# A change to a kernel

A Trainium2 kernel in raw Bass. Each change is traced through the code before it is run; then its result is given, and at the end why.

## The inputs

From the reference program:

~~~python
kernel_name = 'mk_early_fusion_d2_tok_img256_r4_ecc6dc'
~~~

The reference program's inputs, by name, type and shape:

~~~text
x: float32 [8, 1, 1024, 64]
txt: float32 [8, 32, 64]
L0_tok_d_gamma_batched: float32 [1024, 1024]
L0_tok_Wq: float32 [64, 64]
L0_tok_bq: float32 [64]
L0_tok_Wk: float32 [64, 64]
L0_tok_bk: float32 [64]
L0_tok_Wv: float32 [64, 64]
L0_tok_bv: float32 [64]
L0_tok_Wo: float32 [64, 64]
L0_tok_bo: float32 [64]
L0_tok_prelu_a: float32 []
L0_attn_qkv_w: float32 [64, 192]
L0_attn_qkv_b: float32 [192]
L0_attn_proj_w: float32 [64, 64]
L0_attn_proj_b: float32 [64]
L0_attn_rpb_table: float32 [127, 8]
L0_ffn_gate_w: float32 [64, 16]
L0_ffn_gate_b: float32 [16]
L0_ffn_w1: float32 [16, 64, 128]
L0_ffn_b1: float32 [16, 128]
L0_ffn_w2: float32 [16, 128, 64]
L0_ffn_b2: float32 [16, 64]
L0_ffn_gamma: float32 [64]
L0_ffn_beta: float32 [64]
L1_attn_Wq: float32 [64, 64]
L1_attn_Wkv: float32 [128, 64]
L1_attn_Wproj: float32 [64, 64]
L1_attn_bproj: float32 [64]
L1_ffn_ln1_w: float32 [64]
L1_ffn_ln2_w: float32 [64]
L1_ffn_wq: float32 [64, 64]
L1_ffn_wk: float32 [32, 64]
L1_ffn_wv: float32 [32, 64]
L1_ffn_wo: float32 [64, 64]
L1_ffn_router_w: float32 [8, 64]
L1_ffn_w1: float32 [8, 170, 64]
L1_ffn_w2: float32 [8, 64, 170]
L1_ffn_w3: float32 [8, 170, 64]
~~~

## The kernel

This version passes the check below. Parts that the changes do not touch are left out, as marked.

~~~python
from contextlib import ExitStack
import numpy as np
import concourse.bass as bass
from concourse import mybir
F32 = mybir.dt.float32
BF16 = mybir.dt.bfloat16
U32 = mybir.dt.uint32
ALU = mybir.AluOpType
ACT = mybir.ActivationFunctionType
AX = mybir.AxisListType
P = 128
B = 8
TX = 1024
TT = 32
N = TX + TT
C = 64
NT = 9
FULL = 8
NPAD = NT * P
BANK = 512
TH = N // 3
LN_EPS = 1e-5
RMS_EPS = 1e-6
ENGINES = ("sp", "pool", "pe", "act", "dve")
class Names:
    def __init__(self, nc, ctx, const, stage):
        self.nc, self.ctx, self.const, self.stage = nc, ctx, const, stage
        self.side = ("left", "right")[const["building"] % 2]
    def sb(self, name, shape, dt=F32):
        return self.ctx.enter_context(self.nc.sbuf_tensor(f"{self.stage}_{name}", shape, dt, side=self.side))
    def sems(self, *names):
        held, made = self.const["held"][self.const["building"]]
        new = [held.enter_context(self.nc.semaphore(f"{self.stage}_{n}")) for n in names]
        made.extend(new)
        return new
    def pool_dma(self, const, n):
        return [const["ctx"].enter_context(self.nc.semaphore(f"{self.stage}_pool_dma{i}")) for i in range(n)]
# ... lines 38 to 88 left out
def apart(eng, const):
    eng.sem_inc(const["passed"], 1)
def build_constants(nc, const):
    with ExitStack() as ctx:
        zeroed, made = (const["ctx"].enter_context(nc.semaphore(n)) for n in ("cst_zeroed", "cst_made"))
# ... lines 94 to 103 left out
def at_least(eng, sem, value):
    if not isinstance(value, int) or value > 0:
        eng.wait_ge(sem, value)
def by_two(eng, step):
    step(0, 0, True, False)
    for it in range(0, (B - 2) // 2):
        for u in range(2):
            step(it * 2 + (1 + u), (1 + u) % 2, False, False)
    step(B - 1, (B - 1) % 2, False, True)
# ... lines 113 to 118 left out
def arrived(eng, sems, b, par, n=1):
    eng.wait_ge(sems[par], (b // 2 + 1) * 16 * n if isinstance(b, int) else (b - par) * 8 * n + 16 * n)
def token_mix(nc, a, const, ps, h_out):
# ... lines 122 to 125 left out
    ACC, SIDE = (2, 3), (5, 6, 7)
    QK_BANK, V_BANK = (7, 5, 6, 7), 5
    with ExitStack() as ctx:
        nm = Names(nc, ctx, const, "mix")
# ... lines 130 to 166 left out
        S = dict(zip(names, nm.sems(*names)))
# ... lines 168 to 225 left out
                pool.tensor_tensor(xs[:, :, 2, :], xrest[:, :, :], xs[:, :, 1, :], ALU.subtract).then_inc(S["low_made"], 1)
# ... lines 227 to 255 left out
            def values(b, par):
                pe.wait_ge(S["qrest_made"], b * 4 + 2)
                for t in range(nt):
                    for n, (w, xx) in enumerate(((wA, x1), (wB, x1), (wC, x2))):
                        mm = pe.matmul(ps[:, V_BANK, t * C:(t + 1) * C], xx[:, t * P:(t + 1) * P], w[:, V0:V0 + C],
                                       start=n == 0, stop=n == 2)
                mm.then_inc(S["v_mm"], 1)
# ... lines 263 to 291 left out
            def step(b, par, first, last):
                for n in range(NS):
                    scores(b, par, n + 2, last)
                    if n % 2:
                        weigh(b, par, n // 2)
                    beside(b, par, first, last, n, end_parts, front_parts)
# ... lines 298 to 354 left out
            def step(b, par, first, last):
                if not first:
                    end(b - 1, 1 - par)
                    end_rows(b - 1, 1 - par)
                if not last:
                    front(b + 1, 1 - par)
# ... lines 361 to 397 left out
            def values(b, par):
                dve.wait_ge(S["v_mm"], b + 1)
                dve.tensor_tensor(v[:, par, :, :], ps[:, V_BANK, :].rearrange("p (t c) -> p t c", c=C),
                                  bv[:, :].unsqueeze(1).broadcast_to([P, nt, C]), ALU.add).then_inc(S["v_made"], 1)
# ... lines 402 to 410 left out
            def step(b, par, first, last):
                for n in range(NS):
                    dve.wait_ge(S["s_mm"], b * NS + n + 1)
                    at_least(dve, S["pv_mm"], b * nt + n // 2 - 1)
                    dve.tensor_tensor(g[:, n % 4, :], ps[:, n % 2, :], gamT[:, n // 2, (n % 2) * BANK:(n % 2 + 1) * BANK],
                                      ALU.mult).then_inc(S["g_made"], 1)
                    beside(b, par, first, last, n, end_parts, front_parts)
# ... lines 418 to 438 left out
    var_made, root_made, rstd_made = sems
# ... lines 440 to 442 left out
def heads_prep(nc, a, const, ps, h_in, qt_d, kt_d, qs_d, v_d, vt_d):
    H, D = 8, 8
    R = 64
    with ExitStack() as ctx:
        nm = Names(nc, ctx, const, "pre")
        h = nm.sb("h", [P, 2, NT, C])
        bst = nm.sb("bst", [P, NT, 6])
        stats = nm.sb("stats", [P, NT, 2])
        var = nm.sb("var", [P, NT])
        sq = nm.sb("sq", [P, NT])
        rstd = nm.sb("rstd", [P, NT])
        xn = nm.sb("xn", [P, NT, C])
        xT = nm.sb("xT", [C + 1, NPAD])
        w = nm.sb("w", [C + 1, 3 * C])
        qs = nm.sb("qs", [P, NT, H * R], BF16)
        ks = nm.sb("ks", [P, NT, H * R], BF16)
        rest = nm.sb("rest", [P, 5, 2, 2 * C])
        qT = nm.sb("qT", [P, 4, N], BF16)
        kT = nm.sb("kT", [P, 4, N], BF16)
        v = nm.sb("v", [P, 2, NT, H, 32])
        vt = nm.sb("vt", [64, H, 32])
# ... lines 464 to 473 left out
        v_out = nm.sems("v_out0", "v_out1")
# ... lines 475 to 479 left out
        def parts(x, m, slot0, n, step=1):
# ... lines 481 to 600 left out
            def root(b):
                act.wait_ge(var_made, b + 1)
                act.activation(sq[:, :], var[:, :], ACT.Sqrt).then_inc(root_made, 1)
# ... lines 604 to 649 left out
        def _(dve):
# ... lines 651 to 694 left out
            def step(b, par, first, last):
                if not last:
                    norm(b + 1, 1 - par)
                for m in range(NB):
# ... lines 699 to 702 left out
                    for s, (x, has) in enumerate(((qs, 0), (ks, 1))):
                        at_least(dve, low_made, (b - 1) * 2 * NB + 2 * m + s + 1)
                        got = ps[:, 3 + m, 0:n * 3 * C].rearrange("p (t c) -> p t c", c=3 * C)[:, :, s * C:(s + 1) * C]
# ... lines 706 to 746 left out
def attend(nc, a, const, ps, stage, causal, qt_d, kt_d, v_d, vt_d, o_d, corner=None):
# ... lines 748 to 752 left out
    D = 16 if causal else 8
    DV = D + 1
    groups, maxes = third_groups(causal), max_chunks(causal)
    NG, NC, NM = len(groups), sum(len(g) for _, g in groups), len(maxes)
    RING, MRING = 8, 3
    first_chunk = [0]
    for _, g in groups:
# ... lines 760 to 762 left out
    with ExitStack() as ctx:
        nm = Names(nc, ctx, const, stage)
        QW = 2 if causal else 1
        qT = nm.sb("qT", [P, U, 2, N], BF16)
        kT = nm.sb("kT", [P, U, N], BF16)
        ms = nm.sb("ms", [P, NT, QW * P], BF16)
        v = nm.sb("v", [P, U, NT, 2, 32])
        vt = nm.sb("vt", [64, U, 2, 32])
# ... lines 771 to 815 left out
        def _(sp):
# ... lines 817 to 820 left out
            def load(it, u):
                bi, pp = pair_of(it, u)
# ... lines 823 to 825 left out
                heads = [(qT[:, u, :, :], q_in.rearrange("b w p n -> p (b w) n"))] if causal else \
# ... lines 827 to 841 left out
        def _(pool):
# ... lines 843 to 854 left out
            def step(it):
                for u in range(U):
                    pool.wait_ge(o_cp, (it * U + u + 1) * 3)
                    for g in range(4):
                        s, par = g // 2, g % 2
                        bi, pp = pair_of(it, u)
                        r = (2 * pp + s) * DV
                        dst = o_d[bi, par, r:r + DV, :].rearrange("b p n -> (b p) n")
                        pool.dma_start(dst, o[32 * g:32 * g + DV, u % 2, :]).then_inc(stored[u % 2], 16)
# ... lines 864 to 866 left out
        def _(pe):
            enter(pe, const, "pe")
            pe.wait_ge(mask_set if causal else cor_hi, 2 if causal else 3)
            eye = const["eye16"]
            def ring_free(pos, k, last):
                kind, ahead, n = side[pos - MRING]
# ... lines 873 to 906 left out
            def side_step(it, u, pos, last):
                kind, ahead, n = side[pos]
# ... lines 909 to 956 left out
            def values(it, u, g):
# ... lines 958 to 975 left out
            def step(it, last):
                for u in range(U):
                    for g in range(NG):
                        if u == 0 and g == 0:
                            pe.wait_ge(t_cp, (it * U + 1) * QT)
                            scores(it, 0, 0, last)
                        if g + 1 < NG:
                            scores(it, u, g + 1, last)
                        elif u + 1 < U:
                            pe.wait_ge(t_cp, (it * U + u + 2) * QT)
                            scores(it, u + 1, 0, last)
                        values(it, u, g)
# ... lines 988 to 1083 left out
            def step(it, last):
                for u in range(U - 1 if last else U):
                    make(it * U + u + 1, (u + 1) % U)
# ... lines 1087 to 1092 left out
def attend_heads(nc, a, const, ps, qt_d, kt_d, qs_d, v_d, vt_d, o_d, corner):
# ... lines 1094 to 1097 left out
    D = 8
    DV = D + 1
    QT, MRING, PRING = 2, 3, 4
# ... lines 1101 to 1115 left out
    with ExitStack() as ctx:
        nm = Names(nc, ctx, const, stage)
        qT = nm.sb("qT", [P, U, N], BF16)
        qm = nm.sb("qm", [P, 2, N], BF16)
        qs = nm.sb("qs", [P, U, NT, P], BF16)
        kT = nm.sb("kT", [P, U, N], BF16)
# ... lines 1122 to 1124 left out
        vt = nm.sb("vt", [64, U, 2, 32])
# ... lines 1126 to 1154 left out
        def _(sp):
            enter(sp, const, "sp")
            first_loads(sp, const)
            def load(it, u):
                if u == 0:
                    arrived_heads(sp, it)
                bi = bass.ds(it, 1)
# ... lines 1162 to 1179 left out
        def _(pool):
# ... lines 1181 to 1184 left out
            def step(it):
                for u in range(U):
                    pool.wait_ge(o_cp, (it * U + u + 1) * 3)
                    for g in range(4):
                        s, par = g // 2, g % 2
                        r = (2 * u + s) * DV
                        dst = o_d[bass.ds(it, 1), par, r:r + DV, :].rearrange("b p n -> (b p) n")
                        pool.dma_start(dst, o[32 * g:32 * g + DV, u % 2, :]).then_inc(stored[u % 2], 16)
# ... lines 1193 to 1195 left out
        def _(pe):
            enter(pe, const, "pe")
            pe.wait_ge(cor_hi, 3)
            eye = const["eye16"]
            def ring_free(pos, k, last):
                kind, ahead, n = side[pos - MRING]
# ... lines 1202 to 1209 left out
            def max_scores(m, u):
                kind, s, j, c = maxes[m]
# ... lines 1212 to 1237 left out
            def side_step(it, u, pos, last):
                kind, ahead, n = side[pos]
# ... lines 1240 to 1282 left out
            def values(it, u, g):
# ... lines 1284 to 1301 left out
            def step(it, last):
                for u in range(U):
                    for g in range(NG):
                        if u == 0 and g == 0:
                            pe.wait_ge(t_cp, (it * U + 1) * QT)
                            scores(it, 0, 0, last)
                        if g + 1 < NG:
                            scores(it, u, g + 1, last)
                        elif u + 1 < U:
                            pe.wait_ge(t_cp, (it * U + u + 2) * QT)
                            scores(it, u + 1, 0, last)
                        values(it, u, g)
# ... lines 1314 to 1405 left out
            def step(it, last):
                for u in range(U - 1 if last else U):
                    make(it * U + u + 1, (u + 1) % U)
# ... lines 1409 to 1414 left out
def project(nc, a, const, ps, stage, heads, D, o_d, w_in_d, bias_d, res_d, h_out, least=None):
    NO = o_d.shape[1]
    DV = D + 1
    HR = heads * DV
    with ExitStack() as ctx:
        nm = Names(nc, ctx, const, stage)
# ... lines 1421 to 1441 left out
        S = dict(zip(names, nm.sems(*names)))
# ... lines 1443 to 1458 left out
        def _(sp):
# ... lines 1460 to 1466 left out
            def load_rows(b, par):
                bi = bass.ds(b, 1)
# ... lines 1469 to 1471 left out
            def store(b):
                bi = bass.ds(b, 1)
# ... lines 1474 to 1505 left out
                pool.tensor_tensor(xs[:, par, :, 2, :], arest[:, :, :], xs[:, par, :, 1, :], ALU.subtract).then_inc(S["low_made"], 1)
# ... lines 1507 to 1513 left out
            def step(b, par, first, last):
                rest(b, par)
                if not first:
                    back(b - 1, 1 - par)
                low(b, par)
# ... lines 1519 to 1556 left out
            def step(b, par, first, last):
                if not first:
                    stacks(b - 1, 1 - par)
                if not last:
                    front(b + 1, 1 - par)
                if not first:
                    back(b - 1, 1 - par)
# ... lines 1564 to 1587 left out
            def step(b, par, first, last):
                hi(b, par)
                if not first:
                    back(b - 1, 1 - par)
                mid(b, par)
# ... lines 1593 to 1601 left out
        def _(dve):
# ... lines 1603 to 1610 left out
            def front(b, par):
                dve.wait_ge(S["ot_mm"], b + 1)
                for i, (t0, t1) in enumerate(SPAN):
                    n = rows(t0)
                    got = ps[0:n, t0 // 7, (t0 % 7) * HR:(t0 % 7 + t1 - t0) * HR].rearrange("p (a d) -> p a d", d=DV)
# ... lines 1616 to 1622 left out
                for i, (t0, t1) in enumerate(SPAN):
                    n = rows(t0)
                    got = ps[0:n, t0 // 7, (t0 % 7) * HR:(t0 % 7 + t1 - t0) * HR].rearrange("p (a d) -> p a d", d=DV)
# ... lines 1626 to 1642 left out
            def step(b, par, first, last):
                if not last:
                    add_parts(b + 1, 1 - par)
                    front(b + 1, 1 - par)
                if not first:
                    back(b - 1, 1 - par)
# ... lines 1649 to 1660 left out
MT = 6
# ... lines 1662 to 1664 left out
def moe(nc, a, const, ps, stage, relu, E, h_in, outer, h_out, gate_w, gate_b, norm_w, w1_d, b1_d, w3_d, w2_d, b2_d,
# ... lines 1666 to 1682 left out
    with ExitStack() as ctx:
        nm = Names(nc, ctx, const, stage)
# ... lines 1685 to 1698 left out
        stats = nm.sb("stats", [P, MT, 2])
        var = nm.sb("var", [P, MT])
        sq = nm.sb("sq", [P, MT])
        rstd = nm.sb("rstd", [P, MT])
        cen = nm.sb("cen", [P, MT, C])
        xn = nm.sb("xn", [P, 2, MT, C])
# ... lines 1705 to 1741 left out
        S = dict(zip(names, nm.sems(*names)))
        h_sem = nm.sems("h_in0", "h_in1")
        block = const["block"]
        WB, SIDE, ACC = 4, 6, 7
# ... lines 1746 to 1814 left out
            def step(k, par, first, last):
                if not last and not (isinstance(k, int) and k == MK - 2):
                    sp.wait_ge(S["xn_made"], k + 1)
                    load(k + 2, par)
                if k == MK - 1:
                    ahead(sp, const)
                end_rows(k)
                if not first:
                    store(k - 1)
# ... lines 1824 to 1855 left out
            def step(k, par, first, last):
                for n in range(NH):
                    beside(k, par, first, last, n, end_parts, ())
# ... lines 1859 to 1945 left out
            def step(k, par, first, last):
                for n in range(NH):
                    two, one = over(k, par, n + 2, last), over(k, par, n + 1, last)
                    if two:
                        up1(two)
                    if one:
                        spread(one)
                        if not relu:
                            up3(one)
                    down(k, par, n)
                    beside(k, par, first, last, n, end_parts, route_parts)
# ... lines 1957 to 1972 left out
        def _(act):
            enter(act, const, "act")
            def root(j, par):
                act.wait_ge(S["var_made"], j + 1)
                act.activation(sq[:, :], var[:, :], ACT.Sqrt).then_inc(S["root_made"], 1)
# ... lines 1978 to 1995 left out
            def step(k, par, first, last):
                for n in range(NH):
                    m, r = hr(n), (par * NH + n) % RING
                    act.wait_ge(S["z_mm"], k * NH + n + 1)
                    at_least(act, S["g_made" if relu else "sw_made"], k * NH + n - RING + 1)
                    if relu:
                        zb = 2 * r
                        act.activation(act1[0:m, r, :, :], ps[0:m, zb:zb + 2, 0:EN], ACT.Relu, bias=b1[0:m, n:n + 1])\
                            .then_inc(S["act_made"], 1)
                    else:
                        act.activation(act1[0:m, r, :, :], ps[0:m, 0:2, 0:EN], ACT.Silu).then_inc(S["act_made"], 1)
                    beside(k, par, first, last, n, end_parts, route_parts)
# ... lines 2008 to 2014 left out
        def _(dve):
            enter(dve, const, "dve")
            def made(j, name):
                dve.wait_ge(S[name], j + 1)
# ... lines 2019 to 2048 left out
                    dve.tensor_tensor(xn[:, par, :, :], cen[:, :, :], scale, ALU.mult).then_inc(S["xn_made"], 1)
# ... lines 2050 to 2054 left out
            def top_(j, par):
                made(j, "lg_mm")
                got = ps[:, SIDE, 0:MT * E].rearrange("p (t e) -> p t e", e=E)
# ... lines 2058 to 2118 left out
            def add(j, par):
# ... lines 2120 to 2139 left out
                dve.tensor_scalar(var2[:, :], stats2[:, :, 1], LN_EPS, None, ALU.add).then_inc(S["var2_made"], 1)
# ... lines 2141 to 2196 left out
def linear_attn(nc, a, const, ps, h_in, o_d):
    H, D = 8, 8
    DV = D + 1
    with ExitStack() as ctx:
        nm = Names(nc, ctx, const, "lin")
        h = nm.sb("h", [P, 2, NT, C])
        bst = nm.sb("bst", [P, NT, 6])
        stats = nm.sb("stats", [P, NT, 2])
        var = nm.sb("var", [P, NT])
        sq = nm.sb("sq", [P, NT])
        rstd = nm.sb("rstd", [P, NT])
        xn = nm.sb("xn", [P, NT, C])
        xT = nm.sb("xT", [C, N])
# ... lines 2210 to 2224 left out
        S = dict(zip(names, nm.sems(*names)))
# ... lines 2226 to 2237 left out
        def _(sp):
# ... lines 2239 to 2241 left out
            def load(b, par):
                arrived_rows(sp, b)
                bi = bass.ds(b, 1)
                sp.dma_start(h[:, par, 0:FULL, :], h_b[bi, 0:TX, :].rearrange("b (t p) c -> p (b t) c", p=P)).then_inc(h_sem[par], 16)
                sp.dma_start(h[0:TT, par, FULL, :], h_b[bi, TX:N, :].rearrange("b n c -> (b n) c")).then_inc(h_sem[par], 16)
            def step(b, par, ahead):
                if ahead:
                    sp.wait_ge(S["xn_made"], (b + 1) * NT)
                    load(b + 2, par)
# ... lines 2251 to 2263 left out
        def _(pe):
# ... lines 2265 to 2275 left out
            def step(b, par, first, last):
# ... lines 2277 to 2286 left out
                for j in range(3):
                    pe.matmul(ps[0:C, j, 0:TH], wq[:, :], xT[:, j * TH:(j + 1) * TH], start=True, stop=True)\
# ... lines 2289 to 2303 left out
            by_two(pe, step)
        @block.scalar
        def _(act):
            enter(act, const, "act")
            def root(b):
                act.wait_ge(S["var_made"], b + 1)
                act.activation(sq[:, :], var[:, :], ACT.Sqrt).then_inc(S["root_made"], 1)
            def copy_turned(b):
                at_least(act, S["q_mm"], b * 3)
                for c in range(3):
                    n = min(4 * P, N - 4 * c * P)
                    act.wait_ge(S["xt_mm"], b * 3 + c + 1)
                    act.activation(xT[:, 4 * c * P:4 * c * P + n], ps[0:C, 3 + c, 0:n], ACT.Identity)\
                        .then_inc(S["xt_cp"], 1)
            def step(b, par, first, last):
                if not last:
                    root(b + 1)
                at_least(act, S["cx_mm"], b)
                for c, (t0, t1) in enumerate(TILES):
                    n = rows(t0)
                    act.wait_ge(S["kneg_made"], b * 3 + c + 1)
                    act.activation(va[0:n, t0:t1, 0:C],
                                   ps[0:n, 3 + c, 0:(t1 - t0) * P].rearrange("p (t c) -> p t c", c=P)[:, :, C:P],
                                   ACT.Identity).then_inc(S["va_made"], 1)
                    act.activation(kexp[0:n, t0:t1, :], kneg[0:n, t0:t1, :], ACT.Exp).then_inc(S["kexp_made"], 1)
# ... lines 2329 to 2337 left out
            root(0)
            copy_turned(0)
            by_two(act, step)
        @block.vector
        def _(dve):
            enter(dve, const, "dve")
            def made(k, name):
                dve.wait_ge(S[name], k + 1)
            def measure(b, par):
                arrived(dve, h_sem, b, par, 2)
                for t in range(NT):
                    st = dve.bn_stats(bst[:, t, :], h[:, par, t, :])
                st.then_inc(S["st_made"], 1)
                made(b, "st_made")
                apart(dve, const)
                for t in range(NT):
                    st = dve.bn_aggr(stats[:, t, :], bst[:, t, :])
                st.then_inc(S["agg_made"], 1)
                made(b, "agg_made")
                dve.tensor_scalar(var[:, :], stats[:, :, 1], LN_EPS, None, ALU.add).then_inc(S["var_made"], 1)
            def norm(b, par):
                made(b, "root_made")
                dve.reciprocal(rstd[:, :], sq[:, :]).then_inc(S["rstd_made"], 1)
                made(b, "rstd_made")
                at_least(dve, S["xt_mm"], b * 3)
                for t in range(NT):
                    dve.tensor_scalar(xn[:, t, :], h[:, par, t, :], stats[:, t, 0:1], rstd[:, t:t + 1], ALU.subtract,
                                      ALU.mult).then_inc(S["xn_made"], 1)
            def step(b, par, first, last):
                if not last:
                    measure(b + 1, 1 - par)
                for c, (t0, t1) in enumerate(TILES):
                    n = rows(t0)
                    dve.wait_ge(S["kv_mm"], b * 3 + c + 1)
                    k = ps[0:n, 3 + c, 0:(t1 - t0) * P].rearrange("p (t c) -> p t c", c=P)[:, :, 0:C]
                    dve.tensor_scalar(kneg[0:n, t0:t1, :], k, 0.0, None, ALU.min).then_inc(S["kneg_made"], 1)
# ... lines 2374 to 2376 left out
                for c, (t0, t1) in enumerate(TILES):
                    n = rows(t0)
                    k = ps[0:n, 3 + c, 0:(t1 - t0) * P].rearrange("p (t c) -> p t c", c=P)[:, :, 0:C]
                    dve.wait_ge(S["kexp_made"], b * 3 + c + 1)
                    dve.scalar_tensor_tensor(kf[0:n, t0:t1, :], k, 0.0, kexp[0:n, t0:t1, :], ALU.max, ALU.add)\
# ... lines 2382 to 2386 left out
                for j in range(3):
                    dve.wait_ge(S["qexp_made"], b * 3 + j + 1)
                    dve.scalar_tensor_tensor(qf[:, j * TH:(j + 1) * TH], ps[0:C, j, 0:TH], 0.0,
                                             qexp[:, j * TH:(j + 1) * TH], ALU.max, ALU.add).then_inc(S["qf_made"], 1)
                made(b, "cx_mm")
                dve.tensor_tensor(cb[:, :, 0:D], ps[0:C, 6, 0:C].rearrange("c (h d) -> c h d", d=D), block_of[:, :, 0:D],
                                  ALU.mult).then_inc(S["cb_made"], 1)
                dve.tensor_tensor(cb[:, :, D], ps[0:C, 6, C:C + 1].broadcast_to([C, H]), block_of[:, :, D], ALU.mult)\
                    .then_inc(S["cb_made"], 1)
            measure(0, 0)
            norm(0, 0)
            by_two(dve, step)
# ... lines 2399 to 2401 left out
def causal_prep(nc, a, const, ps, h_in, u_d, qt_d, kt_d, v_d, vt_d):
    HQ, HK, D = 4, 2, 16
    HR = HQ + HK
    with ExitStack() as ctx:
        nm = Names(nc, ctx, const, "cpr")
        h = nm.sb("h", [P, 2, NT, C])
        bst = nm.sb("bst", [P, NT, 6])
        stats = nm.sb("stats", [P, NT, 2])
        var = nm.sb("var", [P, 2, NT])
# ... lines 2411 to 2418 stand in the diff
        w = nm.sb("w", [C, 2 * C])
        cos = nm.sb("cos", [P, NT, D])
        sin = nm.sb("sin", [P, NT, D])
        straight = nm.sb("straight", [P, NT, HR, D])
        turned = nm.sb("turned", [P, NT, HR, D])
        rq = nm.sb("rq", [P, NT, HQ, D])
        rk = nm.sb("rk", [P, NT, HK, D])
        dq = nm.sb("dq", [P, NT * HQ, D])
# ... lines 2427 to 2447 stand in the diff
        def fetch(sp):
            for dst, src in ((w[:, :], a["L1_ffn_wqkvT"]), (nw[:, :], a["L1_ffn_ln1_w"].rearrange("(o c) -> o c", o=1)
                                                            .broadcast_to([P, C])),
                             (cos[:, :, :], a["rope_cos"]), (sin[:, :, :], a["rope_sin"])):
                sp.dma_start(dst, src).then_inc(S["w_in"], 16)
        yield fetch
        arrived_rows = const["ready"]
        @block.sync
        def _(sp):
# ... lines 2457 to 2459 left out
            def load(b, par):
                arrived_rows(sp, b)
                bi = bass.ds(b, 1)
                sp.dma_start(h[:, par, 0:FULL, :], h_b[bi, 0:TX, :].rearrange("b (t p) c -> p (b t) c", p=P)).then_inc(h_sem[par], 16)
                for r in (0, TT):
                    sp.dma_start(h[r:r + TT, par, FULL, :], h_b[bi, TX:N, :].rearrange("b n c -> (b n) c")).then_inc(h_sem[par], 16)
            def step(b, par, more):
                bi = bass.ds(b, 1)
                if b == B - 1:
                    ahead(sp, const)
# ... lines 2470 to 2480 stand in the diff
        @block.gpsimd
        def _(pool):
            enter(pool, const, "pool")
            pool.memset(h[:, :, FULL, :], 0.0).then_inc(S["zeroed"], 1)
            pool.memset(qs[:, :, :, :], 0.0).then_inc(S["zeroed"], 1)
            pool.memset(ks[:, :, :, :], 0.0).then_inc(S["zeroed"], 1)
            pool.memset(v[:, :, :, :, :], 0.0).then_inc(S["zeroed"], 1)
            pool.wait_ge(S["zeroed"], 5)
            pool.memset(v[:, :, :, :, D:D + 1], 1.0).then_inc(S["ones_set"], 1)
            pool.memset(ks[:, :, :, 6 * D:6 * D + 3], 1.0).then_inc(S["ones_set"], 1)
            tidy(pool, const)
            def step(b, par, first, last):
                bi = bass.ds(b, 1)
                pool.wait_ge(S["u_made"], b * NT + NT)
                pool.dma_start(u_b[bi, 0:TX, :].rearrange("b (t p) c -> p (b t) c", p=P), u[:, par, 0:FULL, :]).then_inc(u_out[par], 16)
                pool.dma_start(u_b[bi, TX:N, :].rearrange("b n c -> (b n) c"), u[0:TT, par, FULL, :]).then_inc(u_out[par], 16)
                pool.wait_ge(S["vt_made"], b * 4 + 4)
                pool.wait_ge(S["v_made"], b * 6 + 6)
                for k in range(HK):
                    pool.dma_start(v_d[bi, k].rearrange("b p (t s d) -> (b p) t s d", s=2, d=32), v[:, k, :, :, :])\
                        .then_inc(S["v_out"], 16)
                pool.dma_start(vt_d[bi].rearrange("b p n -> (b p) n"), vt[:, :, :, :].rearrange("p k s d -> p (k s d)"))\
                    .then_inc(S["v_out"], 16)
            by_two(pool, step)
        @block.tensor
        def _(pe):
# ... lines 2507 to 2541 stand in the diff
            def root(b):
                act.wait_ge(S["var_made"], b + 1)
                act.activation(sq[:, 0, :], var[:, 0, :], ACT.Sqrt).then_inc(S["root_made"], 1)
            def root2(b):
                act.wait_ge(S["var2_made"], b + 1)
# ... lines 2547 to 2593 stand in the diff
            def made(k, name):
                dve.wait_ge(S[name], k + 1)
            dve.memset(vt[:, :, :, :], 0.0).then_inc(S["zeroed"], 1)
            dve.wait_ge(S["zeroed"], 5)
            for s in range(2):
                dve.memset(vt[s * TT:(s + 1) * TT, :, s, D:D + 1], 1.0)
            dve.wait_ge(S["w_in"], 64)
            dve.tensor_scalar(w[:, 0:C], w[:, 0:C], 0.25, None, ALU.mult).then_inc(S["w_scaled"], 1)
            dve.wait_ge(S["ones_set"], 2)
            def measure(b, par):
# ... lines 2604 to 2607 left out
                made(b, "st_made")
                apart(dve, const)
                for t in range(NT):
                    st = dve.bn_aggr(stats[:, t, :], bst[:, t, :])
                st.then_inc(S["agg_made"], 1)
                made(b, "agg_made")
                dve.tensor_scalar(var[:, 0, :], stats[:, :, 1], LN_EPS, None, ALU.add).then_inc(S["var_made"], 1)
            def norm1(b, par):
                made(b, "root_made")
                dve.reciprocal(rstd[:, 0, :], sq[:, 0, :]).then_inc(S["rstd_made"], 1)
                made(b, "rstd_made")
                if not (isinstance(b, int) and b < 2):
                    dve.wait_ge(u_out[par], (b - par) * 16)
# ... lines 2621 to 2634 stand in the diff
                for t in range(NT):
# ... lines 2636 to 2648 stand in the diff
                    for lo, hi in ((0, half), (half, 0)):
                        dve.tensor_tensor(turned[:, t0:t1, :, lo:lo + half], got[:, :, :, hi:hi + half],
                                          sin[:, t0:t1, lo:lo + half].unsqueeze(2).broadcast_to([P, n, HR, half]), ALU.mult)\
                            .then_inc(S["tu_rope"], 1)
                    dve.wait_ge(S["st_rope"], b * 3 + c + 1)
                    dve.wait_ge(S["tu_rope"], b * 6 + 2 * c + 2)
                    for x, h0, h1 in ((rq, 0, HQ), (rk, HQ, HR)):
# ... lines 2656 to 2662 stand in the diff
                    dve.tensor_tensor(y[:, :, :], flat[i], slots(x, slot, 1)[:, :, 0, :], ALU.subtract)\
                        .then_inc(S["rest_made"], 1)
                for i, (x, y, has, slot) in enumerate(((qs, dq, 3, 5), (ks, dk, 2, 0))):
# ... lines 2666 to 2689 stand in the diff
def _rope(n, d):
    inv = 1.0 / 10000.0 ** (np.arange(0, d, 2, dtype=np.float32) / d)
    f = np.outer(np.arange(n, dtype=np.float32), inv)
    emb = np.concatenate([f, f], axis=-1)
    cos, sin = np.cos(emb).astype(np.float32), np.sin(emb).astype(np.float32)
    sin[:, :d // 2] *= -1
    out = np.zeros((2, NT * P, d), np.float32)
    out[0, :n], out[1, :n] = cos, sin
# ... lines 2698 to 2739 left out
def program(nc, a, out):
    with ExitStack() as ctx:
        ps = ctx.enter_context(nc.psum_tensor("ps", [P, 8, BANK], F32))
        const = {
            "eye": ctx.enter_context(nc.sbuf_tensor("eye", [P, P], F32)),
            "eye16": ctx.enter_context(nc.sbuf_tensor("eye16", [P, P], BF16)),
            "ctx": ctx,
            "passed": ctx.enter_context(nc.semaphore("passed")),
            "tidied": ctx.enter_context(nc.semaphore("tidied")),
            "done": {x: ctx.enter_context(nc.semaphore(f"done_{x}")) for x in ENGINES},
            "held": {}, "fetch": {}, "ready": None, "building": 0, "no": 0,
        }
        def dram(name, shape, dt=F32):
            return nc.dram_tensor(name, shape, dt, kind="Internal").ap()
        hid = [dram(f"hidden_{i}", [B * N, C]) for i in range(5)]
        qt_d = dram("qt_d", [B, 4, P, N], BF16)
        kt_d = dram("kt_d", [B, 4, P, N], BF16)
# ... lines 2757 to 2768 left out
        stages = (
            token_mix(nc, a, const, ps, hid[0]),
            heads_prep(nc, a, const, ps, hid[0], qt_d, kt_d, qs_d, v_d, vt_d),
            attend_heads(nc, a, const, ps, qt_d, kt_d, qs_d, v_d, vt_d, o_d, a["corner"]),
# ... lines 2773 to 2783 left out
        def build(no):
# ... lines 2785 to 2787 left out
            if const["fetch"][no] is None:
# ... lines 2789 to 2817 left out
~~~

## The check

Each version is built for the chip and then run in the instruction-level simulator with its race detector on. The run must end, and the outputs must be finite and agree with the reference within bounds. A version can fail by a data race, a semaphore race, a deadlock, NaN or inf, wrong values, a read of memory that it has not written, or a refusal by the build. The simulator fills memory that was never written with NaN and refuses most reads of bytes that still belong to an earlier tile.

## Change 1, to the kernel above

~~~diff
--- before.py
+++ after.py
@@ -2411,8 +2411,8 @@
         sq = nm.sb("sq", [P, 2, NT])
         rstd = nm.sb("rstd", [P, 2, NT])
         u = nm.sb("u", [P, 2, NT, C])
-        usq = nm.sb("usq", [P, NT, C])
-        ssq = nm.sb("ssq", [P, NT])
+        rsq = nm.sb("rsq", [P, NT])
+        msq = nm.sb("msq", [P, NT])
         xn = nm.sb("xn", [P, NT, C])
         nw = nm.sb("nw", [P, C])
         xT = nm.sb("xT", [C, NPAD])
@@ -2427,21 +2427,31 @@
         dk = nm.sb("dk", [P, NT * HK, D])
         qs = nm.sb("qs", [P, NT, HQ, P], BF16)
         ks = nm.sb("ks", [P, NT, HK, P], BF16)
-        qT = nm.sb("qT", [P, HQ, N], BF16)
-        kT = nm.sb("kT", [P, HK, N], BF16)
+        qT = nm.sb("qT", [P, 2, HQ, N], BF16)
+        kT = nm.sb("kT", [P, 2, HK, N], BF16)
         v = nm.sb("v", [P, HK, NT, 2, 32])
         vt = nm.sb("vt", [64, HK, 2, 32])
         names = ("w_in", "w_scaled", "zeroed", "ones_set", "st_made", "agg_made", "var_made", "root_made",
-                 "rstd_made", "u_made", "usq_made", "ssq_made", "var2_made", "root2_made", "rstd2_made", "xn_made",
+                 "rstd_made", "u_made", "rsq_made", "msq_made", "var2_made", "root2_made", "rstd2_made", "xn_made",
                  "xt_mm", "xt_cp", "qkv_mm", "st_rope", "tu_rope", "r_made", "v_made", "vt_made", "hi_made", "rest_made",
-                 "mid_made", "low_made", "qt_mm", "q_cp", "k_cp", "tail_cp", "q_out", "k_out")
+                 "mid_made", "low_made", "turn_mm", "dve_cp", "act_cp")
         S = dict(zip(names, nm.sems(*names)))
         S["v_out"], *u_out = nm.pool_dma(const, 3)
         h_sem = nm.sems("h_in0", "h_in1")
+        qk_out = nm.sems("qk_out0", "qk_out1")
         block = const["block"]
         h_b = h_in.rearrange("(b n) c -> b n c", n=N)
         u_b = u_d.rearrange("(b n) c -> b n c", n=N)
         TILES = [(0, 4), (4, 8), (8, 9)]
+        XT, QKV, TURN = 0, 2, 5
+        TURNS = (("q", 0, "dve"), ("q", 2, "act"), ("q", 1, "dve"), ("q", 3, "act"), ("k", 0, "act"), ("k", 1, "act"),
+                 (None, None, "dve"))
+        NTURN = len(TURNS)
+        by_engine = {e: [n for n, (_, _, x) in enumerate(TURNS) if x == e] for e in ("dve", "act")}
+        def copied(n):
+            b, c = divmod(n, NTURN)
+            e = TURNS[c][2]
+            return S[f"{e}_cp"], b * len(by_engine[e]) + by_engine[e].index(c) + 1
         def slots(x, slot0, n, step=1):
             t = x[:, :, :, :].rearrange("p t h r -> p (t h) r")[:, :, slot0 * D:6 * D]
             return t.rearrange("p a (s d) -> p a s d", d=D)[:, :, 0:(n - 1) * step + 1:step, :]
@@ -2470,11 +2480,10 @@
                 if more:
                     sp.wait_ge(S["u_made"], (b + 1) * NT)
                     load(b + 2, par)
-                sp.wait_ge(S["q_cp"], b * HQ + HQ)
-                sp.wait_ge(S["tail_cp"], b * 2 + 2)
-                sp.dma_start(qt_d[bi].rearrange("b u w p n -> p (b u w) n"), qT[:, :, :]).then_inc(S["q_out"], 16)
-                sp.wait_ge(S["k_cp"], b * HK + HK)
-                sp.dma_start(kt_d[bi].rearrange("b u p n -> p (b u) n"), kT[:, :, :]).then_inc(S["k_out"], 16)
+                for e in ("dve", "act"):
+                    sp.wait_ge(S[f"{e}_cp"], (b + 1) * len(by_engine[e]))
+                sp.dma_start(qt_d[bi].rearrange("b u w p n -> p (b u w) n"), qT[:, par, :, :]).then_inc(qk_out[par], 16)
+                sp.dma_start(kt_d[bi].rearrange("b u p n -> p (b u) n"), kT[:, par, :, :]).then_inc(qk_out[par], 16)
             load(0, 0)
             load(1, 1)
             two_ahead(sp, step)
@@ -2507,35 +2516,50 @@
             enter(pe, const, "pe")
             pe.wait_ge(S["w_in"], 64)
             pe.wait_ge(S["w_scaled"], 1)
-            for b in range(0, B):
-                pe.wait_ge(S["tail_cp"], b * 2)
-                pe.wait_ge(S["k_cp"], b * HK)
+            def rows_turn(b):
                 for t in range(NT):
+                    c = t // 4
+                    if t % 4 == 0:
+                        at_least(pe, S["xt_cp"], b * 3 + (1 if c == 2 else 0))
                     pe.wait_ge(S["xn_made"], b * NT + t + 1)
-                    apart(pe, const)
-                    mm = pe.transpose(ps[0:C, t // 4, (t % 4) * P:(t % 4 + 1) * P], xn[:, t, :], const["eye"][:, :])
+                    mm = pe.transpose(ps[0:C, XT + c % 2, (t % 4) * P:(t % 4 + 1) * P], xn[:, t, :], const["eye"][:, :])
                     if t % 4 == 3 or t == NT - 1:
                         mm.then_inc(S["xt_mm"], 1)
+            def heads(b):
+                at_least(pe, S["tu_rope"], b * 6)
+                at_least(pe, S["st_rope"], b * 3)
+                at_least(pe, S["v_made"], b * 6)
+                at_least(pe, S["vt_made"], b * 4)
                 for t in range(NT):
-                    pe.wait_ge(S["xt_cp"], b * 3 + t // 4 + 1)
-                    mm = pe.matmul(ps[:, 3 + t // 4, (t % 4) * P:(t % 4 + 1) * P], xT[:, t * P:(t + 1) * P], w[:, :],
+                    if t % 4 == 0:
+                        pe.wait_ge(S["xt_cp"], b * 3 + t // 4 + 1)
+                    mm = pe.matmul(ps[:, QKV + t // 4, (t % 4) * P:(t % 4 + 1) * P], xT[:, t * P:(t + 1) * P], w[:, :],
                                    start=True, stop=True)
                     if t % 4 == 3 or t == NT - 1:
                         mm.then_inc(S["qkv_mm"], 1)
+            def stacks_turn(b):
                 pe.wait_ge(S["low_made"], b * 2 + 2)
-                pe.wait_ge(S["v_made"], b * 6 + 6)
-                for c in range(HR + 1):
-                    if c < HR:
-                        src, i = (qs, c) if c < HQ else (ks, c - HQ)
-                        bank = ps[:, c, :].bitcast(BF16)
+                for c, (kind, i, _) in enumerate(TURNS):
+                    n = b * NTURN + c
+                    if n >= 3:
+                        pe.wait_ge(*copied(n - 3))
+                    bank = ps[:, TURN + n % 3, :].bitcast(BF16)
+                    if kind is not None:
+                        src = qs if kind == "q" else ks
                         for t in range(FULL):
                             mm = pe.transpose(bank[:, t * P:(t + 1) * P], src[:, t, i, :], const["eye16"][:, :])
                     else:
-                        bank = ps[:, c, :].bitcast(BF16)
-                        for i in range(HR):
-                            src, j = (qs, i) if i < HQ else (ks, i - HQ)
-                            mm = pe.transpose(bank[:, i * TT:(i + 1) * TT], src[0:TT, FULL, j, :], const["eye16"][0:TT, 0:TT])
-                    mm.then_inc(S["qt_mm"], 1)
+                        for x in range(HR):
+                            src, y = (qs, x) if x < HQ else (ks, x - HQ)
+                            mm = pe.transpose(bank[:, x * TT:(x + 1) * TT], src[0:TT, FULL, y, :], const["eye16"][0:TT, 0:TT])
+                    mm.then_inc(S["turn_mm"], 1)
+            rows_turn(0)
+            heads(0)
+            for b in range(B):
+                if b + 1 < B:
+                    rows_turn(b + 1)
+                    heads(b + 1)
+                stacks_turn(b)
         @block.scalar
         def _(act):
             enter(act, const, "act")
@@ -2547,47 +2571,61 @@
                 act.activation(sq[:, 1, :], var[:, 1, :], ACT.Sqrt).then_inc(S["root2_made"], 1)
             def values(b, c):
                 t0, t1 = TILES[c]
-                act.wait_ge(S["r_made"], b * 6 + 2 * c + 2)
-                got = ps[:, 3 + c, 0:(t1 - t0) * P].rearrange("p (t c) -> p t c", c=P)
+                act.wait_ge(S["st_rope"], b * 3 + c + 1)
+                act.wait_ge(S["tu_rope"], b * 6 + 2 * c + 2)
+                got = ps[:, QKV + c, 0:(t1 - t0) * P].rearrange("p (t c) -> p t c", c=P)
                 for k in range(HK):
                     act.activation(v[:, k, t0:t1, :, 0:D],
                                    got[:, :, 96 + k * D:96 + (k + 1) * D].unsqueeze(2).broadcast_to([P, t1 - t0, 2, D]),
                                    ACT.Identity).then_inc(S["v_made"], 1)
-            def step(b, par, first, last):
+            def rows_turned(b):
                 for c in range(3):
                     n = min(4, NT - 4 * c) * P
                     act.wait_ge(S["xt_mm"], b * 3 + c + 1)
-                    act.activation(xT[:, 4 * c * P:4 * c * P + n], ps[0:C, c, 0:n], ACT.Identity).then_inc(S["xt_cp"], 1)
-                if not last:
-                    root(b + 1)
-                act.wait_ge(S["v_out"], b * 16 * 3)
-                act.wait_ge(S["qt_mm"], b * (HR + 1))
-                for c in range(2):
+                    if c == 0:
+                        at_least(act, S["qkv_mm"], b * 3)
+                    act.activation(xT[:, 4 * c * P:4 * c * P + n], ps[0:C, XT + c % 2, 0:n], ACT.Identity).then_inc(S["xt_cp"], 1)
+            def step(b, par, first, last):
+                at_least(act, S["v_out"], b * 16 * 3)
+                for c in range(3):
                     values(b, c)
+                for s in range(2):
+                    for k in range(HK):
+                        act.activation(vt[s * TT:(s + 1) * TT, k, s, 0:D],
+                                       ps[s * TT:(s + 1) * TT, QKV + 2, 96 + k * D:96 + (k + 1) * D], ACT.Identity)\
+                            .then_inc(S["vt_made"], 1)
+                at_least(act, S["turn_mm"], b * NTURN)
                 act.wait_ge(S["r_made"], b * 6 + 6)
                 act.activation(slots(qs, 0, 3), rq[:, :, :, :].rearrange("p t h d -> p (t h) d").unsqueeze(2)
                                .broadcast_to([P, NT * HQ, 3, D]), ACT.Identity).then_inc(S["hi_made"], 1)
                 act.activation(slots(ks, 1, 3, 2), rk[:, :, :, :].rearrange("p t h d -> p (t h) d").unsqueeze(2)
                                .broadcast_to([P, NT * HK, 3, D]), ACT.Identity).then_inc(S["hi_made"], 1)
-                values(b, 2)
-                for s in range(2):
-                    for k in range(HK):
-                        act.activation(vt[s * TT:(s + 1) * TT, k, s, 0:D],
-                                       ps[s * TT:(s + 1) * TT, 5, 96 + k * D:96 + (k + 1) * D], ACT.Identity)\
-                            .then_inc(S["vt_made"], 1)
                 if not last:
-                    root2(b + 1)
+                    rows_turned(b + 1)
                 for i, (x, y, slot, step, n) in enumerate(((qs, dq, 3, 1, NT * HQ), (ks, dk, 2, 2, NT * HK))):
                     act.wait_ge(S["rest_made"], b * 2 + i + 1)
                     act.activation(slots(x, slot, 2, step), y[:, :, :].unsqueeze(2).broadcast_to([P, n, 2, D]), ACT.Identity)\
                         .then_inc(S["mid_made"], 1)
-                act.wait_ge(S["k_out"], b * 16)
-                for c in range(HQ, HR):
-                    act.wait_ge(S["qt_mm"], b * (HR + 1) + c + 1)
-                    act.activation(kT[:, c - HQ, 0:TX], ps[:, c, :].bitcast(BF16), ACT.Identity).then_inc(S["k_cp"], 1)
+                if b + 2 < B:
+                    root(b + 2)
+                if b >= 2:
+                    act.wait_ge(qk_out[par], (b // 2) * 32)
+                for c in by_engine["act"]:
+                    kind, i, _ = TURNS[c]
+                    n = b * NTURN + c
+                    act.wait_ge(S["turn_mm"], n + 1)
+                    dst = qT if kind == "q" else kT
+                    act.activation(dst[:, par, i, 0:TX], ps[:, TURN + n % 3, :].bitcast(BF16), ACT.Identity)\
+                        .then_inc(S["act_cp"], 1)
+                if b + 2 < B:
+                    root2(b + 2)
             root(0)
             root2(0)
-            by_two(act, step)
+            rows_turned(0)
+            root(1)
+            root2(1)
+            for b in range(B):
+                step(b, b % 2, b == 0, b == B - 1)
         @block.vector
         def _(dve):
             enter(dve, const, "dve")
@@ -2621,14 +2659,14 @@
                 for t in range(NT):
                     dve.tensor_scalar(u[:, par, t, :], h[:, par, t, :], stats[:, t, 0:1], rstd[:, 0, t:t + 1], ALU.subtract,
                                       ALU.mult).then_inc(S["u_made"], 1)
-                dve.wait_ge(S["u_made"], b * NT + NT)
-                dve.tensor_tensor(usq[:, :, :], u[:, par, :, :], u[:, par, :, :], ALU.mult).then_inc(S["usq_made"], 1)
-                made(b, "usq_made")
-                dve.tensor_reduce(ssq[:, :], usq[:, :, :], AX.X, ALU.add).then_inc(S["ssq_made"], 1)
-                made(b, "ssq_made")
-                dve.tensor_scalar(var[:, 1, :], ssq[:, :], 1.0 / C, RMS_EPS, ALU.mult, ALU.add).then_inc(S["var2_made"], 1)
+                dve.tensor_tensor(rsq[:, :], rstd[:, 0, :], rstd[:, 0, :], ALU.mult).then_inc(S["rsq_made"], 1)
+                made(b, "rsq_made")
+                dve.tensor_tensor(msq[:, :], rsq[:, :], stats[:, :, 1], ALU.mult).then_inc(S["msq_made"], 1)
+                made(b, "msq_made")
+                dve.tensor_scalar(var[:, 1, :], msq[:, :], RMS_EPS, None, ALU.add).then_inc(S["var2_made"], 1)
             def norm2(b, par):
                 made(b, "root2_made")
+                dve.wait_ge(S["u_made"], b * NT + NT)
                 dve.reciprocal(rstd[:, 1, :], sq[:, 1, :]).then_inc(S["rstd2_made"], 1)
                 made(b, "rstd2_made")
                 at_least(dve, S["xt_mm"], b * 3)
@@ -2636,13 +2674,11 @@
                     dve.scalar_tensor_tensor(xn[:, t, :], u[:, par, t, :], rstd[:, 1, t:t + 1], nw[:, :], ALU.mult, ALU.mult)\
                         .then_inc(S["xn_made"], 1)
             def step(b, par, first, last):
-                if not last:
-                    measure(b + 1, 1 - par)
                 half = D // 2
                 for c, (t0, t1) in enumerate(TILES):
                     n = t1 - t0
                     dve.wait_ge(S["qkv_mm"], b * 3 + c + 1)
-                    got = ps[:, 3 + c, 0:n * P].rearrange("p (t c) -> p t c", c=P)[:, :, 0:HR * D]\
+                    got = ps[:, QKV + c, 0:n * P].rearrange("p (t c) -> p t c", c=P)[:, :, 0:HR * D]\
                         .rearrange("p t (h d) -> p t h d", d=D)
                     dve.tensor_tensor(straight[:, t0:t1, :, :], got, cos[:, t0:t1, :].unsqueeze(2)
                                       .broadcast_to([P, n, HR, D]), ALU.mult).then_inc(S["st_rope"], 1)
@@ -2656,7 +2692,7 @@
                         dve.tensor_tensor(x[:, t0:t1, :, :], straight[:, t0:t1, h0:h1, :], turned[:, t0:t1, h0:h1, :],
                                           ALU.add).then_inc(S["r_made"], 1)
                 if not last:
-                    norm1(b + 1, 1 - par)
+                    norm2(b + 1, 1 - par)
                 flat = [x[:, :, :, :].rearrange("p t h d -> p (t h) d") for x in (rq, rk)]
                 for i, (x, y, slot) in enumerate(((qs, dq, 0), (ks, dk, 1))):
                     dve.wait_ge(S["hi_made"], b * 2 + i + 1)
@@ -2666,24 +2702,31 @@
                     dve.wait_ge(S["mid_made"], b * 2 + i + 1)
                     dve.tensor_tensor(slots(x, slot, 1)[:, :, 0, :], y[:, :, :], slots(x, has, 1)[:, :, 0, :], ALU.subtract)\
                         .then_inc(S["low_made"], 1)
-                if not last:
-                    norm2(b + 1, 1 - par)
-                dve.wait_ge(S["q_out"], b * 16)
-                for c in range(HQ):
-                    dve.wait_ge(S["qt_mm"], b * (HR + 1) + c + 1)
-                    dve.tensor_copy(qT[:, c, 0:TX], ps[:, c, :].bitcast(BF16)).then_inc(S["q_cp"], 1)
-                dve.wait_ge(S["qt_mm"], (b + 1) * (HR + 1))
-                dve.wait_ge(S["k_out"], b * 16)
-                for x, h0, h1 in ((qT, 0, HQ), (kT, HQ, HR)):
-                    dve.tensor_copy(x[:, :, TX:N], ps[:, HR, :].bitcast(BF16)[:, h0 * TT:h1 * TT]
-                                    .rearrange("p (u n) -> p u n", n=TT)).then_inc(S["tail_cp"], 1)
+                if b + 2 < B:
+                    measure(b + 2, par)
+                    norm1(b + 2, par)
+                if b >= 2:
+                    dve.wait_ge(qk_out[par], (b // 2) * 32)
+                for c in by_engine["dve"]:
+                    kind, i, _ = TURNS[c]
+                    n = b * NTURN + c
+                    dve.wait_ge(S["turn_mm"], n + 1)
+                    bank = ps[:, TURN + n % 3, :].bitcast(BF16)
+                    if kind is not None:
+                        dve.tensor_copy(qT[:, par, i, 0:TX], bank).then_inc(S["dve_cp"], 1)
+                    else:
+                        dve.tensor_copy(qT[:, par, :, TX:N], bank[:, 0:HQ * TT].rearrange("p (u n) -> p u n", n=TT))
+                        dve.tensor_copy(kT[:, par, :, TX:N], bank[:, HQ * TT:HR * TT].rearrange("p (u n) -> p u n", n=TT))\
+                            .then_inc(S["dve_cp"], 1)
             measure(0, 0)
             norm1(0, 0)
             norm2(0, 0)
-            by_two(dve, step)
+            measure(1, 1)
+            norm1(1, 1)
+            for b in range(B):
+                step(b, b % 2, b == 0, b == B - 1)
         def ready(sp, b):
-            for x in (S["q_out"], S["k_out"]):
-                sp.wait_ge(x, 16 * (b + 1))
+            sp.wait_ge(qk_out[b % 2], 32 * (b // 2 + 1))
             sp.wait_ge(S["v_out"], 48 * (b + 1))
             sp.wait_ge(u_out[b % 2], 32 * (b // 2 + 1))
         yield ready
~~~

### Trace

1. Hunks in order.
- Buffers: `usq`, `ssq` go; `rsq`, `msq` [P, NT] come.
- `qT` and `kT` gain a parity dimension. `q_cp/k_cp/tail_cp/qt_mm/q_out/k_out` give way to `turn_mm/dve_cp/act_cp` and `qk_out[2]`. Banks become XT 0-1, QKV 2-4, TURN 5-7.
- SP: waits on both copy counts, stores from `qT[:, par]` and `kT[:, par]`.
- PE: `rows_turn`, `heads`, `stacks_turn`, with batch b+1 ahead of the stacks of b; `apart(pe, const)` is gone.
- ACT: `values` waits on the rope counts; `rows_turned(b+1)` moves into the middle; `root`/`root2` run two ahead; four bank copies.
- DVE: second variance computed from `rstd` and `stats`; `norm2(b+1)` after rope; `measure`/`norm1` two ahead; three bank jobs.
- `ready`: waits on `qk_out[b % 2]`.

2. Space and names. `qT` adds 4*1056*2 = 8448 bytes, `kT` adds 4224, `usq` frees 2304: about 10.3 KB more. The printed tiles of this stage come to roughly 87 KB after the change; the stage alive on the other side has left-out tiles, so no total can be formed. Semaphores: six names leave, five arrive. No printed line still uses a removed name. Bank indices end at 5 + 2 = 7, inside eight banks.

3. Is the new variance the same number? `u = (h - mean) * rstd`, so mean(u²) = rstd² * var. `rsq` squares `rstd[:, 0, :]`, `msq` multiplies by `stats[:, :, 1]`, which is the variance to which `LN_EPS` is added. The old form was sum/C + `RMS_EPS`; the new one adds the same `RMS_EPS`. Zero rows give 0 + 1e-6, still finite. Each dependent pair has a wait: `made(b, "rstd_made")`, `made(b, "rsq_made")`, `made(b, "msq_made")`. The Trainium skill's page "VectorE: DVE Perf Modes" warns that DRAIN does not protect a same-engine read-after-write. The wait on `u` used to sit in `norm1`; it reappears in `norm2` as `dve.wait_ge(S["u_made"], b * NT + NT)`, before `xn` reads `u`.

4. Do single-copy small tiles survive running two ahead? In step 0 the DVE does `norm2(1)`, later `measure(2)` and `norm1(2)`. `var[:, 0]` was read by `root(1)`, awaited in `norm1(1)`. `var[:, 1]` was read by `root2(1)`, awaited in `norm2(1)`. `stats` and `rstd[:, 0]` were read by the `u` instructions of batch 1, awaited through `u_made` 18 in `norm2(1)`. `sq` is rewritten only after `var_made`/`var2_made`, which the DVE raises after waiting `rstd_made`/`rstd2_made` of the previous batch. `u[:, 0]` for batch 2 waits `u_out[0]` at (2-0)*16 = 32, the two stores of batch 0; batch 7 waits (7-1)*16 = 96, three batches of 32. All holds.

5. `h`. `measure(b+2)` needs `load(b+2)`, issued in SP step b after `u_made` (b+1)*NT. SP step b follows the copy waits of step b-1. Those copies precede DVE step b and do not depend on it, so `measure(2)` in step 0 and `measure(7)` in step 5 both get their rows.

6. XT banks. Chunk 0 of b uses bank 0, last used by chunk 2 of b-1: wait `xt_cp` >= 3b. Chunk 1 uses bank 1, last read as copy 3b-1: the same wait covers it. Chunk 2 returns to bank 0 and waits 3b+1, the chunk 0 copy. `xT` is overwritten in `rows_turned(b)` after `at_least(act, S["qkv_mm"], b * 3)`, so all matmuls of b-1 are done. `xn` is rewritten after `xt_mm` 3b.

7. QKV banks. `heads(1)` waits `tu_rope` 6, `st_rope` 3, `v_made` 6, `vt_made` 4. Per batch those are 3*2, 3, 3*2 and 2*2 increments, so every reader of banks 2-4 has finished. Can ACT and DVE meet in one bank, the collision described by the Trainium skill's page "PSUM — Partial Sum Buffer"? `values` used to wait on `r_made`; it now waits `st_rope` 3b+c+1 and `tu_rope` 6b+2c+2. These are precisely the DVE instructions that read PSUM; the adds behind `r_made` read SBUF only. `vt` reads bank 4 after `values(b, 2)` waited. No meeting.

8. TURN banks. DVE owns c = 0, 2, 6, ACT owns 1, 3, 4, 5. For n = 3, `copied(0)` gives `dve_cp` 1. For n = 7 (b = 1, c = 0), `copied(4)` gives `act_cp` 3: ACT's third job is c = 4, right. n = 9 waits `copied(6)`, `dve_cp` 3. n = 55 waits `copied(52)`: b = 7, c = 3, `act_cp` 28+2 = 30, right. Job 6 makes two copies and only the second increments; the Trainium skill gives the VectorE queue as strict FIFO, and `measure` likewise increments only on its last `bn_stats`. Shapes: 1024 bf16 per bank match `0:TX`; tails are columns 0:128 as [P, 4, 32] and 128:192 as [P, 2, 32].

9. `qT`/`kT` reuse. At b = 2 both copiers wait `qk_out[0]` 32, two stores of 16; at b = 7, `qk_out[1]` 96 after batches 1, 3, 5. SP waits 3(b+1) and 4(b+1) before storing. Two stores share a semaphore, but only the full 32 is awaited and the next pair is issued after copiers saw it, so no partial count misleads. `ready` asks 32*(b//2+1), the same shape as `u_out`.

10. Stacks `qs`/`ks`. ACT's `hi` of b waits `turn_mm` 7b, all transposes of b-1. `mid` follows `rest_made`, low follows `mid_made`, PE waits `low_made` 2b+2. `dq`/`dk` are rewritten after `mid_made` of the previous batch was awaited. Sound.

11. Is there a cycle? Step 0: DVE rope(0), then `norm2(1)` needs `root2(1)`, in ACT's prologue. ACT's prologue blocks in `rows_turned(0)` on `xn` of 0, which DVE made before `measure(1)`. PE then does `rows_turn(1)`, with ACT reaching `rows_turned(1)` after `hi(0)`; `hi(0)` needs only rope. `heads(1)` needs `values(0)` and `vt(0)`, already issued. `stacks_turn(0)` needs low(0), which needs `mid(0)`, after `rows_turned(1)`. DVE `norm1(2)` waits `root(2)`, placed before ACT's copies and needing only `measure(2)`. Copies interleave through PE; `root2(2)` follows, needed by `norm2(3-1)` in step 1. A middle step 4 has the same shape. At b = 6 and 7 the `b + 2 < B` guards agree on both engines, and `not last` agrees for `norm2`, `rows_turned` and PE's b+1. Totals match.

12. The removed `apart(pe, const)` only did `sem_inc(const["passed"], 1)`. Any wait on `passed` or reason for the spacing stands in left-out lines; no printed line waits on it. The `xn_made` wait before each transpose remains, so the data order stands.

13. `v` reuse: ACT waits `v_out` 48b, three stores a batch. Pool's step is unchanged and needs `u_made`, `vt_made`, `v_made`, each reached in the same ACT/DVE step.

14. Weighing: no fault found. The riskiest new access is PE reusing three TURN banks read by two engines, closed by `pe.wait_ge(*copied(n - 3))`; the next is ACT reading the QKV bank beside the DVE, closed by the two rope waits. Residual doubt lies in the unseen space total and in `passed`. The forecast is a pass.

Verdict before the run: it passes the check (chance of passing: 85 in 100).

### Result

The version passed the check. It also gave the right result on a Trainium2 chip.

## Why change 1 passed

A near version failed with a data race:

~~~text
PsumBankConflict: PSUM bank conflict (core 0): Activation READ(ps) and the earlier DVE READ(ps) both use PSUM bank 2, partitions 0-31, and nothing orders them: the earlier instruction is DVE instruction #3590 and engine Activation is only synchronized with DVE instructions through #3587.
Prior Instruction I-32775 : DVE TensorTensor out=[dt.float32@cpr_turned_set+8:[[864, 128], [16, 24], [1, 8]]] in=[dt.float32@ps_set+1024:[[4096, 128], [128, 4], [16, 6], [1, 8]], dt.float32@cpr_sin_set+8:[[144, 128], [16, 4], [0, 6], [1, 8]]] op=AluOpType.mult  update:S[cpr_tu_rope]++1
[cut]
~~~

From that version to this one (the hunks that bear on the fault; 5 others are left out):

~~~diff
--- before.py
+++ after.py
@@ -2571,5 +2572,6 @@
             def values(b, c):
                 t0, t1 = TILES[c]
-                act.wait_ge(S["qkv_mm"], b * 3 + c + 1)
+                act.wait_ge(S["st_rope"], b * 3 + c + 1)
+                act.wait_ge(S["tu_rope"], b * 6 + 2 * c + 2)
                 got = ps[:, QKV + c, 0:(t1 - t0) * P].rearrange("p (t c) -> p t c", c=P)
                 for k in range(HK):
~~~

The likeliest break was two engines reading one QKV bank. ACT's `values` no longer waits on `r_made`, while DVE's rope reads the same `ps[:, QKV + c, ...]`. The passing version waits `st_rope` for `b * 3 + c + 1` and `tu_rope` for `b * 6 + 2 * c + 2`. These counts cover the one straight product and both turned products of chunk c, which are DVE's only reads of that bank. The later adds read SBUF.

The near version waited only `qkv_mm`, which orders PE before ACT but not DVE before ACT. Its message names bank 2 (`QKV + 0`) and a DVE `TensorTensor` into `cpr_turned_set+8` from `ps_set+1024`, updating `cpr_tu_rope`: the second turned product of chunk 0. ACT was synchronized only through #3587, and that product is #3590. The ACT side is likely a copy in `values`; the message prints only its read.

The deciding rule is in the message and in the PSUM page: two engines may not use one bank and quadrant at once, two reads included.

The TURN banks stay ordered by `pe.wait_ge(*copied(n - 3))`.

The trace in hindsight. The forecast was right. Step 7 decided it, closing the near version's conflict with the two rope waits; step 14 ranked that access only second.
Step 2, "roughly 87 KB": the printed tiles sum to 76,736 bytes per partition. Step 2, "six names leave, five arrive": with `usq_made`, `ssq_made`, `rsq_made` and `msq_made` counted, eight leave and seven arrive.
Step 13, "each reached in the same ACT/DVE step": `u_made` for batch b comes from `norm1(b)` in DVE step b-2 or the prologue.
The pass settles the space doubt of step 2 and, for this run, the removed `apart(pe, const)` of step 12, which rested on left-out lines.

To carry over. When a change moves a PSUM reader from a late wait to an earlier one, list every instruction of the other engine that touches that bank, reads too, and check that the new counts cover the last of them that is not itself ordered after the reader.
